# A change to a kernel

A Trainium2 kernel in raw Bass. Each change is traced through the code before it is run; then its result is given, and at the end why.

## The inputs

From the reference program:

~~~python
kernel_name = 'mk_prb_d1_jaxref_r8_7fb352'
~~~

The reference program's inputs, by name, type and shape:

~~~text
L0_attn_x: float32 [4, 1024, 128]
L0_attn_ln1_w: float32 [128]
L0_attn_ln1_b: float32 [128]
L0_attn_wqkv_w: float32 [128, 384]
L0_attn_wg_w: float32 [128, 128]
L0_attn_wo_w: float32 [128, 128]
L0_attn_gn_w: float32 [2]
L0_attn_gn_b: float32 [2]
L0_attn_ln2_w: float32 [128]
L0_attn_ln2_b: float32 [128]
L0_attn_w1_w: float32 [128, 128]
L0_attn_w1_b: float32 [128]
L0_attn_w2_w: float32 [128, 128]
L0_attn_w2_b: float32 [128]
L0_ffn_Wfc_s: float32 [128, 512]
L0_ffn_bfc_s: float32 [512]
L0_ffn_Wproj_s: float32 [512, 128]
L0_ffn_bproj_s: float32 [128]
L0_ffn_Wr: float32 [128, 8]
L0_ffn_Wfc: float32 [8, 128, 512]
L0_ffn_bfc: float32 [8, 512]
L0_ffn_Wproj: float32 [8, 512, 128]
L0_ffn_bproj: float32 [8, 128]
~~~

## The kernel

This version passes the check below. Parts that the changes do not touch are left out, as marked.

~~~python
from contextlib import ExitStack
import numpy as np
import concourse.bass as bass
from concourse import mybir
ALU = mybir.AluOpType
ACT = mybir.ActivationFunctionType
AX = mybir.AxisListType
F32 = mybir.dt.float32
I32 = mybir.dt.int32
P = 128
B, S, D = 4, 1024, 128
TILES = B * S // P
GROUPS = TILES // 4
TB = S // P
NH, HD, ROT = 2, 64, 32
E, HID = 8, 512
HC = HID // P
EPS = 1e-5
BLOCKS = TILES * 2 // 4 + 2
RT = 4 * BLOCKS
NBH = B * NH
def constants():
# ... lines 23 to 28 left out
    scale = base[None, :] ** ((t.astype(np.float64) - S // 2) / 512.0)[:, None]
    scale = np.concatenate((scale, scale), axis=-1)
# ... lines 31 to 54 left out
def pipeline(eng, outer, inner, stages):
    longest = max(lag for lag, _ in stages)
    filled = (longest + 1) // inner + 1
    def step(o, i):
        for lag, fn in stages:
            oo, ii = o + (i - lag) // inner, (i - lag) % inner
            if not isinstance(oo, int) or 0 <= oo < outer:
                fn(oo, ii)
    for o in range(filled):
        for i in range(inner):
            step(o, i)
    if outer - filled == 1:
        filled, o = outer, outer - 1
        for i in range(inner):
            step(o, i)
    if filled < outer:
        with eng.Fori(filled, outer) as o:
            for i in range(inner):
                step(o, i)
    for i in range(longest):
        step(outer, i)
def by_group(fn):
    return lambda b, u: fn(2 * b + u // 4) if u % 4 == 3 else None
def by_sequence(fn):
    return lambda b, u: fn(b) if u == TB - 1 else None
def wait(eng, sem, n):
    if not isinstance(n, int) or n > 0:
        eng.wait_ge(sem, n)
def build(nc, a, const, cols, out):
    with ExitStack() as ctx:
        def sb(name, shape, dt=F32):
            return ctx.enter_context(nc.sbuf_tensor(name, shape, dt))
        def sem(name):
            return ctx.enter_context(nc.semaphore(name))
        bank = [ctx.enter_context(nc.psum_tensor(f"bank{i}", [P, 512], F32)) for i in range(2)]
        pair = ctx.enter_context(nc.psum_tensor("bank2_3", [P, 2, 512], F32))
        bank += [pair[:, 0, :], pair[:, 1, :]]
        bank += [ctx.enter_context(nc.psum_tensor(f"bank{i}", [P, 512], F32)) for i in range(4, 8)]
        slots_x = nc.dram_tensor("slots_x", (RT * P, D), F32, kind="Internal").ap()
        slots_y = nc.dram_tensor("slots_y", (RT * P, D), F32, kind="Internal").ap()
        cst = sb("cst", [P, const.shape[1]])
        C = {k: cst[:, lo:hi] for k, (lo, hi) in cols.items()}
        ident, ones = C["ident"], C["ones"]
# ... lines 98 to 104 left out
        wr = sb("wr", [P, E])
# ... lines 106 to 109 left out
        vec = sb("vec", [P, 48])
# ... lines 111 to 114 left out
        R_FC, R_FCS, R_L1W, R_L1B, R_L2W, R_L2B, R_W1B = 0, 32, 36, 37, 38, 39, 40
        N_ROWS = 41
        x_all = sb("x_all", [P, TILES, D])
        xn_all = sb("xn_all", [P, TILES, D])
        xnT = sb("xnT", [P, TILES * P])
        hT = sb("hT", [P, TILES * P])
        gate_all = sb("gate_all", [P, TILES * P])
        y2_all = gate_all[:, :].rearrange("p (t d) -> p t d", d=D)
        ret_all = sb("ret_all", [P, TILES * P])
        stats = sb("stats", [P, 2, 4, 6])
        mv = sb("mv", [P, 2, 4, 2])
        ve = sb("ve", [P, 2, 4])
        ra, rb, rc = sb("ra", [P, 2, 4]), sb("rb", [P, 2, 4]), sb("rc", [P, 4])
        xr, hr = sb("xr", [P, 2, 4, D]), sb("hr", [P, 2, 4, D])
        tr = sb("tr", [P, 2, 512])
        work = sb("work", [P, 4096])
# ... lines 131 to 136 left out
        ys = sb("ys", [P, 2, 4, D])
        zeros = sb("zeros", [P, 256])
        raw = work[:, 0:1536].rearrange("p (r n) -> p r n", r=4)
        qk = work[:, 1536:2560].rearrange("p (r n) -> p r n", r=4)
        rt1_r, rt2_r = sb("rt1", [P, 2, 2, NH, ROT]), sb("rt2", [P, 2, 2, NH, ROT])
        vd = work[:, 2560:3072].rearrange("p (r n) -> p r n", r=4)
        kT = sb("kT", [P, 4, P])
        qT = sb("qT", [P, 4, P])
        stm = work[:, 3072:4096].rearrange("p (r h n) -> p r h n", r=4, h=NH)
        rs = sb("rs", [P, 4, D])
        yg = sb("yg", [P, 4, 2, D])
        ob = wfc[:, 3072:4096].rearrange("p (r u n) -> p r u n", r=2, u=4)
# ... lines 149 to 162 left out
        gsum, gsq, gnm, gva, gvb, gna, gnc = (sb(n, [P, B]) for n in ("gsum", "gsq", "gnm", "gva", "gvb", "gna", "gnc"))
        squares = wproj[:, 0:2048].rearrange("p (r n) -> p r n", r=2)
        yn_r = wproj[:, 2048:3072].rearrange("p (r n) -> p r n", r=2)
        yT, zT, aT = (wfc[:, j * 1024:(j + 1) * 1024].rearrange("p (r n) -> p r n", r=2) for j in range(3))
        gT = sb("gT", [E, 2, 512])
        names = """tables_in cst_in vec_in win_in wr_in wshared_in wexp_in watt_in zero_in x_in0 x_in1 xn_kept0 xn_kept1 zeroed pre_pe pre_act ve_ready r_ready
            xn_done tr_ready xnt_done ht_done lg_ready link_v link_p mask_ready rank_ready dd_ready ex_ready idx_ready off_ready scattered
            fc_ready gs_done proj_ready acc_done xs_in0 xs_in1 xt_ready xt_copied h_ready hs_copied ht2_ready hb_done gelu_done y_ready
            ys_done st_done0 st_done1 roped vd_done qkt_ready st_ready state_ready o_ready gath0 gath1 gath2 gath3 combined gsum_ready
# ... lines 172 to 177 left out
        x_d = a["L0_attn_x"].rearrange("b (t p) d -> p (b t) d", p=P)
# ... lines 179 to 181 left out
        def _(sp):
            def sp_wait(sem, n):
                wait(sp, sem, n)
                if not isinstance(n, int):
                    sp.sem_inc(s["sp_passed"], 1)
            def load_x(o, i):
                n, t = 16 * o, 8 * o + 4 * i
                sp_wait(s[f"x_in{i}"], n)
                sp.dma_start(x_all[:, bass.ds(t, 4), :], x_d[:, bass.ds(t, 4), :]).then_inc(s[f"x_in{i}"], 16)
            def keep_xn(o, i):
                done, n, t = 2 * o + i + 1, 16 * o, 8 * o + 4 * i
                sp_wait(s["xn_done"], done)
                sp_wait(s[f"xn_kept{i}"], n)
                sp.dma_start(xn_all[:, bass.ds(t, 4), :], xr[:, i, :, :]).then_inc(s[f"xn_kept{i}"], 16)
            load_x(0, 0)
            late = cols["ropec"][0]
            sp.dma_start(cst[:, 0:late], const[:, 0:late]).then_inc(s["cst_in"], 16)
            load_x(0, 1)
            for i, v in enumerate((a["L0_attn_ln1_w"], a["L0_attn_ln1_b"], a["L0_attn_ln2_w"], a["L0_attn_ln2_b"], a["L0_attn_w1_b"])):
                sp.dma_start(rows[R_L1W + i:R_L1W + i + 1, :], one_row(v)).then_inc(s["vec_in"], 16)
            sp.dma_start(rows[R_FC:R_FC + E * HC, :], a["L0_ffn_bfc"].rearrange("e (c p) -> (e c) p", p=P)).then_inc(s["vec_in"], 16)
            sp.dma_start(rows[R_FCS:R_FCS + HC, :], a["L0_ffn_bfc_s"].rearrange("(c p) -> c p", p=P)).then_inc(s["vec_in"], 16)
            sp.dma_start(out_rows[0:1, :], one_row(a["L0_attn_w2_b"])).then_inc(s["vec_in"], 16)
            sp.dma_start(out_rows[1:2, :], one_row(a["L0_ffn_bproj_s"])).then_inc(s["vec_in"], 16)
            sp.dma_start(gn_rows[:, 0:1], a["L0_attn_gn_w"].rearrange("(n o) -> n o", o=1)).then_inc(s["vec_in"], 16)
            sp.dma_start(gn_rows[:, 1:2], a["L0_attn_gn_b"].rearrange("(n o) -> n o", o=1)).then_inc(s["vec_in"], 16)
            sp.dma_start(wr[:, :], a["L0_ffn_Wr"]).then_inc(s["wr_in"], 16)
            pipeline(sp, 4, 2, [(0, lambda o, i: load_x(o, i) if not isinstance(o, int) or o else None), (2, keep_xn)])
            sp.wait_ge(s["zero_in"], 1)
            sp.dma_start(slots_x.rearrange("(p q n) d -> p q (n d)", p=P, n=2), zeros[:, :].unsqueeze(1).broadcast_to([P, RT // 2, 256])).then_inc(s["zeroed"], 16)
            sp.dma_start(wfc_s[:, :], a["L0_ffn_Wfc_s"]).then_inc(s["wshared_in"], 16)
            sp.dma_start(wproj_s[:, :, :], a["L0_ffn_Wproj_s"].rearrange("(c p) d -> p c d", p=P)).then_inc(s["wshared_in"], 16)
            sp.dma_start(wg[:, :], a["L0_attn_wg_w"]).then_inc(s["wshared_in"], 16)
            sp.dma_start(wfc[:, :].rearrange("p (e n) -> p e n", e=E), a["L0_ffn_Wfc"].rearrange("e p n -> p e n")).then_inc(s["wexp_in"], 16)
# ... lines 216 to 223 left out
            def load_slots(o, i):
                read, n, q = 8 * o + 4 * i - 4, 16 * o, 2 * o + i
                sp_wait(s["xt_ready"], read)
                sp_wait(s[f"xs_in{i}"], n)
                sp.dma_start(xin[:, i, :, :], slots_x.rearrange("(q u p) d -> q p u d", u=4, p=P)[bass.ds(q, 1)].rearrange("q p u d -> p (q u) d")).then_inc(s[f"xs_in{i}"], 16)
            def store_slots(o, i):
                done, n, q = 8 * o + 4 * i + 4, 16 * o, 2 * o + i
                sp_wait(s["ys_done"], done)
                sp_wait(s[f"st_done{i}"], n)
                sp.dma_start(slots_y.rearrange("(q u p) d -> q p u d", u=4, p=P)[bass.ds(q, 1)].rearrange("q p u d -> p (q u) d"), ys[:, i, :, :]).then_inc(s[f"st_done{i}"], 16)
# ... lines 234 to 236 left out
            def store_out(o, i):
                done, n, t = 2 * o + i + 1, 16 * o, 8 * o + 4 * i
                sp_wait(s["fin_ready"], done)
                sp_wait(s[f"out_done{i}"], n)
                sp.dma_start(out_d[:, bass.ds(t, 4), :], ob[:, i, :, :]).then_inc(s[f"out_done{i}"], 16)
# ... lines 242 to 245 left out
        def _(pe):
# ... lines 247 to 249 left out
            pe.matmul(bank[6][:, 0:D], ones[0:2, 0:P], out_rows[:, :], start=True, stop=True)
            pe.matmul(bank[6][:, D:D + 2], C["heads"][0:NH, :], gn_rows[:, :], start=True, stop=True).then_inc(s["pre_pe"], 1)
            pe.wait_ge(s["wr_in"], 16)
            def p1_transpose(o, i):
                k = 2 * o + i
                pe.wait_ge(s["xn_done"], k + 1)
                wait(pe, s["ht_done"], k - 1)
                for u in range(4):
                    pe.transpose(bank[i][:, u * P:(u + 1) * P], xr[:, i, u, :], ident)
                for u in range(4):
                    last = pe.transpose(bank[2 + i][:, u * P:(u + 1) * P], hr[:, i, u, :], ident)
                last.then_inc(s["tr_ready"], 1)
            def p1_logits(o, i):
                k = 2 * o + i
                pe.wait_ge(s["xnt_done"], k + 1)
                for u in range(4):
                    last = pe.matmul(bank[4][:, bass.ds(k * 4 * E + u * E, E)], tr[:, i, u * P:(u + 1) * P], wr[:, :], start=True, stop=True)
                last.then_inc(s["lg_ready"], 1)
            pipeline(pe, 4, 2, [(0, p1_transpose), (1, p1_logits)])
            def ranks():
                pe.wait_ge(s["mask_ready"], 1)
                pe.matmul(bank[5][:, 0:256], C["before"], ta[:, :, :].rearrange("p t e -> p (t e)"), start=True, stop=True)
                pe.matmul(bank[6][:, 0:256], ones[:, 0:P], ta[:, :, :].rearrange("p t e -> p (t e)"), start=True, stop=True).then_inc(s["rank_ready"], 1)
            def fc(o, i):
                k = 2 * o + i
# ... lines 275 to 294 left out
            def expert(o, i):
                return pe.value_load(off_w[0:1, bass.ds(8 * o + i, 1)], min_val=0, max_val=(E - 1) * HID)
# ... lines 297 to 329 left out
            def take(n):
                wait(pe, s[f"drained{n}"], used[n])
                used[n] += 1
            def project(b, u):
                k = TB * b + u
                take(0)
                pe.matmul(bank[0][:, 0:384], hT[:, k * P:(k + 1) * P], w_in[:, :], start=True, stop=True).then_inc(s["qkv_ready"], 1)
            def qk_transpose(b, u):
                k = TB * b + u
                pe.wait_ge(s["roped"], k + 1)
                take(1)
                for j in range(2):
                    last = pe.transpose(bank[1][:, j * P:(j + 1) * P], qk[:, u % 4, j * P:(j + 1) * P], ident)
                last.then_inc(s["qkt_ready"], 1)
            def scores(b, u):
                k = TB * b + u
                pe.wait_ge(s["drained1"], k + 1)
                take(2)
                for h in range(NH):
                    hp = slice(h * HD, (h + 1) * HD)
                    last = pe.matmul(pair[:, h, 0:P], kT[hp, u % 4, :], qT[hp, u % 4, :], start=True, stop=True)
                last.then_inc(s["st_ready"], 1)
                pe.wait_ge(s["vd_done"], k + 1)
                take(4)
                pe.matmul(bank[4][:, 0:D], qk[:, u % 4, P:2 * P], vd[:, u % 4, :], start=(u == 0), stop=True, skip_group_check=True).then_inc(s["state_ready"], 1)
            def outputs(b, u):
                k = TB * b + u
                pe.wait_ge(s["drained2"], k + 1)
                wait(pe, s["drained4"], k)
                take(5)
                if u > 0:
                    pe.matmul(bank[5][:, 0:P], rs[:, (u - 1) % 4, :], qT[:, u % 4, :], start=True, stop=False, skip_group_check=True)
                for h in range(NH):
                    hp = slice(h * HD, (h + 1) * HD)
                    last = pe.matmul(bank[5][hp, 0:P], vd[:, u % 4, hp], stm[:, u % 4, h, :], start=(u == 0), stop=True, skip_group_check=True)
                last.then_inc(s["o_ready"], 1)
            def norm_sum(b, src, ready, done):
                pe.wait_ge(s[ready], b + 1)
                take(7)
                pe.matmul(bank[7][:, 0:1], C["head"], src[:, b:b + 1], start=True, stop=True).then_inc(s[done], 1)
# ... lines 370 to 381 left out
            def w1_mm(k):
                pe.wait_ge(s["drained6"], 2 * k + 2)
                take(7)
                pe.matmul(bank[7][:, :], w1[:, :], zT[:, k % 2, :], start=True, stop=True).then_inc(s["m1_ready"], 1)
                take(7)
                for v in range(4):
                    last = pe.transpose(bank[7][0:E, v * P:(v + 1) * P], gate[:, 4 * k + v, :], ident)
                last.then_inc(s["tg_ready"], 1)
            def w2_mm(k):
                take(7)
                for v in range(4):
                    pe.matmul(bank[7][:, v * P:(v + 1) * P], aT[:, k % 2, v * P:(v + 1) * P], w2[:, :], start=True, stop=False)
                    last = pe.matmul(bank[7][:, v * P:(v + 1) * P], gT[:, k % 2, v * P:(v + 1) * P], bproj[:, :], start=False, stop=True)
                last.then_inc(s["m2_ready"], 1)
            pipeline(pe, B, TB, [(0, project), (2, qk_transpose), (4, outputs), (3, scores),
                                 (5, by_sequence(lambda b: norm_sum(b, gsum, "gsum_ready", "gtot_ready"))),
                                 (7, by_sequence(lambda b: norm_sum(b, gsq, "gsq_ready", "gtot2_ready"))),
                                 (14, by_group(wo_mm)), (16, by_group(z_transpose)), (17, by_group(w1_mm)), (18, by_group(w2_mm))])
        @block.scalar
        def _(act):
            act.wait_ge(s["pre_pe"], 1)
            act.activation(vec[:, 0:N_ROWS], bank[5][:, 0:N_ROWS], ACT.Copy)
            act.activation(out_bias[:, :], bank[6][:, 0:D], ACT.Copy)
            act.activation(gn[:, :], bank[6][:, D:D + 2], ACT.Copy).then_inc(s["pre_act"], 1)
            act.wait_ge(s["pre_act"], 1)
            def p1_copy(o, i):
                k = 2 * o + i
                act.wait_ge(s["tr_ready"], k + 1)
                wait(act, s["lg_ready"], k - 1)
                act.activation(tr[:, i, :], bank[i][:, :], ACT.Copy).then_inc(s["xnt_done"], 1)
                act.activation(xnT[:, bass.ds(k * 512, 512)], bank[i][:, :], ACT.Copy)
                act.activation(hT[:, bass.ds(k * 512, 512)], bank[2 + i][:, :], ACT.Identity, bias=vec[:, R_L1B:R_L1B + 1], scale=vec[:, R_L1W:R_L1W + 1]).then_inc(s["ht_done"], 1)
            pipeline(act, 4, 2, [(0, p1_copy)])
            act.wait_ge(s["dd_ready"], 1)
            act.activation(g2[:, :], dd[:, :], ACT.Exp).then_inc(s["ex_ready"], 1)
            def shared_gelu(o, i):
                k = 2 * o + i
                wait(act, s["proj_ready"], k - 1)
                for c in range(HC):
                    act.wait_ge(s["fc_ready"], HC * k + c + 1)
                    act.activation(gs[:, i, c, :], bank[c][:, :], ACT.Gelu_apprx_tanh, bias=vec[:, R_FCS + c:R_FCS + c + 1]).then_inc(s["gs_done"], 1)
# ... lines 423 to 426 left out
            def xt_copy(o, i):
                k = 8 * o + i
                act.wait_ge(s["xt_ready"], k + 1)
                wait(act, s["h_ready"], k - 1)
                act.activation(xts[:, i % 2, :], bank[0][:, 0:P], ACT.Copy).then_inc(s["xt_copied"], 1)
            def h_copy(o, i):
                k = 8 * o + i
                act.wait_ge(s["h_ready"], k + 1)
                wait(act, s["ht2_ready"], k - 1)
                act.activation(hs[:, i % 2, :], bank[1 + i % 2][:, :], ACT.Copy).then_inc(s["hs_copied"], 1)
# ... lines 437 to 440 left out
                act.activation(gt[:, i % 2, :], hb[:, i % 2, :], ACT.Gelu_apprx_tanh).then_inc(s["gelu_done"], 1)
            pipeline(act, RT // 8, 8, [(0, xt_copy), (1, h_copy), (2, gelu)])
            act.wait_ge(s["rs_zero"], 1)
            def qkv_copy(b, u):
                k = TB * b + u
                act.wait_ge(s["qkv_ready"], k + 1)
                wait(act, s["roped"], k - 3)
                wait(act, s["vd_done"], k - 3)
                act.activation(raw[:, u % 4, :], bank[0][:, 0:384], ACT.Copy).then_inc(s["drained0"], 1)
            def kt_copy(b, u):
                k = TB * b + u
                act.wait_ge(s["qkt_ready"], k + 1)
                wait(act, s["o_ready"], k - 3)
                act.activation(qT[:, u % 4, :], bank[1][:, 0:P], ACT.Copy)
                act.activation(kT[:, u % 4, :], bank[1][:, P:2 * P], ACT.Copy).then_inc(s["drained1"], 1)
            def r_copy(b, u):
                k = TB * b + u
                act.wait_ge(s["state_ready"], k + 1)
                wait(act, s["o_ready"], k - 2)
                for h in range(NH):
                    hp = slice(h * HD, (h + 1) * HD)
                    last = act.activation(rs[hp, u % 4, hp], bank[4][hp, hp], ACT.Copy)
                last.then_inc(s["drained4"], 1)
            def norm_first(b):
                act.wait_ge(s["drained5"], TB * (b + 1))
                wait(act, s["gsq_ready"], b)
                act.activation(squares[:, 0, :], ret_all[:, b * S:(b + 1) * S], ACT.Copy, accum_out=gsum[:, b:b + 1]).then_inc(s["gsum_ready"], 1)
            def norm_second(b):
                act.wait_ge(s["gmean_ready"], b + 1)
                act.activation(squares[:, 1, :], ret_all[:, b * S:(b + 1) * S], ACT.Square, bias=gnm[:, b:b + 1], accum_out=gsq[:, b:b + 1]).then_inc(s["gsq_ready"], 1)
# ... lines 471 to 475 left out
            def z_copy(k):
                act.wait_ge(s["t2_ready"], k + 1)
                wait(act, s["m1_ready"], k - 1)
                act.activation(zT[:, k % 2, :], bank[6][:, :], ACT.Identity, bias=vec[:, R_L2B:R_L2B + 1], scale=vec[:, R_L2W:R_L2W + 1]).then_inc(s["drained6"], 1)
            def ffn_gelu(k):
                act.wait_ge(s["m1_ready"], k + 1)
                wait(act, s["m2_ready"], k - 1)
                act.activation(aT[:, k % 2, :], bank[7][:, :], ACT.Gelu, bias=vec[:, R_W1B:R_W1B + 1]).then_inc(s["drained7"], 1)
                act.wait_ge(s["tg_ready"], k + 1)
                act.activation(gT[:, k % 2, :], bank[7][0:E, :], ACT.Copy).then_inc(s["drained7"], 1)
            pipeline(act, B, TB, [(0, qkv_copy), (2, kt_copy), (3, r_copy), (5, by_sequence(norm_first)), (6, by_sequence(norm_second)),
                                  (13, by_group(yn)), (16, by_group(z_copy)), (17, by_group(ffn_gelu))])
        @block.gpsimd
        def _(pool):
            pool.memset(zeros[:, :], 0.0).then_inc(s["zero_in"], 1)
            pool.memset(rs[:, :, :], 0.0).then_inc(s["rs_zero"], 1)
            pool.wait_ge(s["cst_in"], 16)
            chain = [0]
            def link(ins):
                chain[0] += 1
                ins.then_inc(s["link_p"], 1)
                pool.wait_ge(s["link_p"], chain[0])
            def rsqrt(o, i):
                k = 2 * o + i
                n = 5 * k
                pool.wait_ge(s["ve_ready"], k + 1)
                wait(pool, s["xn_done"], k - 1)
                v = mv[:, i, :, 1]
                steps = (
                    lambda: pool.tensor_tensor(ra[:, i, :], ve[:, i, :], C["mhalf"][:, 0:4], ALU.pow),
                    lambda: pool.tensor_tensor(rb[:, i, :], v, ra[:, i, :], ALU.mult),
                    lambda: pool.tensor_tensor(rb[:, i, :], rb[:, i, :], ra[:, i, :], ALU.mult),
                    lambda: pool.tensor_tensor(rc[:, :], rb[:, i, :], C["eps"], ALU.add),
                    lambda: pool.tensor_tensor(rb[:, i, :], rc[:, :], C["mhalf"][:, 0:4], ALU.pow),
                )
                for j, f in enumerate(steps):
                    f().then_inc(s["rsq"], 1)
                    pool.wait_ge(s["rsq"], n + j + 1)
                pool.tensor_tensor(rb[:, i, :], rb[:, i, :], ra[:, i, :], ALU.mult).then_inc(s["r_ready"], 1)
            pipeline(pool, 4, 2, [(0, rsqrt)])
            pool.wait_ge(s["idx_ready"], 1)
            for i in range(2):
                pool.wait_ge(s[f"xn_kept{i}"], 16 * 4)
            pool.wait_ge(s["zeroed"], 16)
            for t in range(TILES):
                for idx in (idx1, idx2):
                    pool.indirect_dma_start(out=slots_x, out_offset=bass.IndirectOffsetOnAxis(ap=idx[:, t:t + 1], axis=0),
                                            in_=xn_all[:, t, :], in_offset=None).then_inc(s["scattered"], 16)
            def norms_after(t):
                if t % TB == 7 and TB < t <= TB * (B + 1):
                    b = t // TB - 1
                    pool.wait_ge(s["gve_ready"], b + 1)
                    pool.tensor_tensor(gvb[:, b:b + 1], gva[:, b:b + 1], C["mhalf"][:, 0:1], ALU.pow).then_inc(s["gr_ready"], 1)
                if t % 4 == 2 and 0 <= (t - 18) // 4 < GROUPS:
                    k = (t - 18) // 4
                    pool.wait_ge(s["ve2_ready"], k + 1)
                    pool.tensor_tensor(ra[:, k % 2, :], ve[:, k % 2, :], C["mhalf"][:, 0:4], ALU.pow).then_inc(s["r2_ready"], 1)
            for i in range(2):
                pool.wait_ge(s[f"st_done{i}"], 16 * BLOCKS // 2)
            pool.wait_ge(s["tables_in"], 16)
            for t in range(TILES):
# ... lines 537 to 539 left out
                for j, idx in enumerate((idx1, idx2)):
                    pool.indirect_dma_start(out=yg[:, t % 4, j, :], out_offset=None, in_=slots_y,
                                            in_offset=bass.IndirectOffsetOnAxis(ap=idx[:, t:t + 1], axis=0)).then_inc(s[f"gath{t % 4}"], 16)
                pool.wait_ge(s["drained0"], t + 1)
                if t >= 4:
                    pool.wait_ge(s["o_ready"], t - 3)
                pool.tensor_tensor(vd[:, t % 4, :].rearrange("p (h d) -> p h d", h=NH), raw[:, t % 4, 256:384].rearrange("p (h d) -> p h d", h=NH),
                                   deck[:, u, :].unsqueeze(2).broadcast_to([P, NH, HD]), ALU.mult).then_inc(s["vd_done"], 1)
                norms_after(t)
            for t in range(TILES, TILES + 16):
                norms_after(t)
        @block.vector
        def _(dve):
            chain = [0]
            def link(ins):
                chain[0] += 1
                ins.then_inc(s["link_v"], 1)
                dve.wait_ge(s["link_v"], chain[0])
            def moments(x4, i, k, stat, aggr, ready):
                for u in range(4):
                    last = dve.bn_stats(stats[:, i, u, :], x4(u))
                last.then_inc(s[stat], 1)
                dve.wait_ge(s[stat], k + 1)
                dve.sem_inc(s["stats_landed"], 1)
                for u in range(4):
                    last = dve.bn_aggr(mv[:, i, u, :], stats[:, i, u, :])
                last.then_inc(s[aggr], 1)
                dve.wait_ge(s[aggr], k + 1)
                dve.tensor_scalar(ve[:, i, :], mv[:, i, :, 1], EPS, None, ALU.add).then_inc(s[ready], 1)
            def p1_moments(o, i):
                k = 2 * o + i
                dve.wait_ge(s[f"x_in{i}"], 16 * (o + 1))
                moments(lambda u: x_all[:, bass.ds(4 * k + u, 1), :].rearrange("p t d -> p (t d)"), i, k, "st1", "ag1", "ve_ready")
            def p1_norm(o, i):
                k = 2 * o + i
                dve.wait_ge(s["r_ready"], k + 1)
                wait(dve, s[f"xn_kept{i}"], 16 * o)
                wait(dve, s["tr_ready"], k - 1)
                for r, ring in ((ra, xr), (rb, hr)):
                    for u in range(4):
                        last = dve.tensor_scalar(ring[:, i, u, :], x_all[:, bass.ds(4 * k + u, 1), :].rearrange("p t d -> p (t d)"),
                                                 mv[:, i, u, 0:1], r[:, i, u:u + 1], ALU.subtract, ALU.mult)
                last.then_inc(s["xn_done"], 1)
            pipeline(dve, 4, 2, [(0, p1_moments), (1, p1_norm)])
            em8 = C["em8"].unsqueeze(1).broadcast_to([P, TILES, E])
            wide = lambda m: m[:, :].unsqueeze(2).broadcast_to([P, TILES, E])
            by_e = lambda m: m.rearrange("p t e -> p e t")
            dve.wait_ge(s["lg_ready"], GROUPS)
            link(dve.tensor_copy(lg[:, :, :].rearrange("p t e -> p (t e)"), bank[4][:, 0:256]))
            for m, oh in ((m1, oh1), (m2, oh2)):
# ... lines 590 to 679 left out
            dve.sem_inc(s["mish_steps"], 1)
            pipeline(dve, RT // 8, 8, [(0, add_bias), (2, y_out), (0, mish)])
            def rope(b, u):
                k = TB * b + u
                dve.wait_ge(s["drained0"], k + 1)
                wait(dve, s["state_ready"], k - 3)
                src = raw[:, u % 4, 0:256].rearrange("p (s h d) -> p s h d", s=2, h=NH)
                dst = qk[:, u % 4, :].rearrange("p (s h d) -> p s h d", s=2, h=NH)
                rt1, rt2 = rt1_r[:, u % 2], rt2_r[:, u % 2]
                wait(dve, s["roped"], k - 1)
                over = lambda m, n: m.unsqueeze(2).broadcast_to([P, 2, NH, n])
                dve.tensor_tensor(rt1[:, :, :, :], src[:, :, :, 0:ROT], over(ropec[:, u, :, :], ROT), ALU.mult)
                dve.tensor_tensor(rt2[:, :, :, 0::2], src[:, :, :, 1:ROT:2], over(ropes[:, u, :, 0::2], ROT // 2), ALU.mult)
                dve.tensor_tensor(rt2[:, :, :, 1::2], src[:, :, :, 0:ROT:2], over(ropes[:, u, :, 1::2], ROT // 2), ALU.mult).then_inc(s["rot_parts"], 1)
                dve.tensor_copy(dst[:, :, :, ROT:HD], src[:, :, :, ROT:HD])
                dve.wait_ge(s["rot_parts"], k + 1)
                dve.tensor_tensor(dst[:, :, :, 0:ROT], rt1[:, :, :, :], rt2[:, :, :, :], ALU.add).then_inc(s["roped"], 1)
# ... lines 697 to 702 left out
            def ret_out(b, u):
                k = TB * b + u
                dve.wait_ge(s["o_ready"], k + 1)
                dve.tensor_tensor(ret_all[:, k * P:(k + 1) * P], bank[5][:, 0:P], decq[:, u, :], ALU.mult).then_inc(s["drained5"], 1)
# ... lines 707 to 729 left out
            def y_mul(k):
                dve.wait_ge(s["yn_done"], k + 1)
                wait(dve, s["wo_ready"], k - 1)
                dve.tensor_tensor(yT[:, k % 2, :], yn_r[:, k % 2, :], gate_all[:, k * 512:(k + 1) * 512], ALU.mult).then_inc(s["yt_done"], 1)
# ... lines 734 to 746 left out
            def final(k):
# ... lines 748 to 751 left out
                dve.wait_ge(s["fin_ready"], k + 1)
                dve.sem_inc(s["drained7"], 1)
            dve.wait_ge(s["tables_in"], 16)
            pipeline(dve, B, TB, [(0, rope), (3, mask), (4, ret_out), (2, combine), (5, by_sequence(norm_mean)), (7, by_sequence(norm_var)), (8, by_sequence(norm_scale)),
                                  (13, by_group(y_mul)), (14, by_group(y2)), (15, by_group(z0)), (18, by_group(final))])
_INS = ["L0_attn_x", "L0_attn_ln1_w", "L0_attn_ln1_b", "L0_attn_wqkv_w", "L0_attn_wg_w", "L0_attn_wo_w", "L0_attn_gn_w", "L0_attn_gn_b",
        "L0_attn_ln2_w", "L0_attn_ln2_b", "L0_attn_w1_w", "L0_attn_w1_b", "L0_attn_w2_w", "L0_attn_w2_b", "L0_ffn_Wfc_s", "L0_ffn_bfc_s",
        "L0_ffn_Wproj_s", "L0_ffn_bproj_s", "L0_ffn_Wr", "L0_ffn_Wfc", "L0_ffn_bfc", "L0_ffn_Wproj", "L0_ffn_bproj"]
def kernel(**inputs):
# ... lines 761 to 764 left out
    for name in _INS:
        arrays[name] = np.ascontiguousarray(inputs[name])
        args[name] = nc.dram_tensor(name, arrays[name].shape, F32, kind="ExternalInput").ap()
    parts, cols, at = constants(), {}, 0
# ... lines 769 to 772 left out
    const = nc.dram_tensor("const", arrays["const"].shape, F32, kind="ExternalInput").ap()
    out = nc.dram_tensor("out", (B, S, D), F32, kind="ExternalOutput").ap()
# ... lines 775 to 777 left out
~~~

## The check

Each version is built for the chip and then run in the instruction-level simulator with its race detector on. The run must end, and the outputs must be finite and agree with the reference within bounds. A version can fail by a data race, a semaphore race, a deadlock, NaN or inf, wrong values, a read of memory that it has not written, or a refusal by the build. The simulator fills memory that was never written with NaN and refuses most reads of bytes that still belong to an earlier tile. The race detector takes semaphore waits and drains, with what follows from them, as order. Queue order serves between TensorE's matmuls and transposes, except in the row-tile case below; on another engine it does not order a compute instruction's write after an earlier compute instruction's read, whatever the distance. It also counts as data races, when nothing orders them, two engines on one PSUM bank and 32-partition quadrant, reads included; two matmuls from different row tiles of one tiling mode into one bank and quadrant; and two Pool instructions in which different Q7 cores both read or both write the same 16 partitions, the cores being counted from each operand's start partition. A wait on an engine's compute instruction covers its earlier compute instructions. Most reads of SBUF or PSUM bytes last written under another tensor's name are refused, padding included.

## Change 1, to the kernel above

~~~diff
--- before.py
+++ after.py
@@ -73,6 +73,8 @@
                 step(o, i)
     for i in range(longest):
         step(outer, i)
+def groups(eng, stages):
+    pipeline(eng, 1, GROUPS, [(lag, lambda o, i, fn=fn: fn(i)) for lag, fn in stages])
 def by_group(fn):
     return lambda b, u: fn(2 * b + u // 4) if u % 4 == 3 else None
 def by_sequence(fn):
@@ -121,10 +123,10 @@
         gate_all = sb("gate_all", [P, TILES * P])
         y2_all = gate_all[:, :].rearrange("p (t d) -> p t d", d=D)
         ret_all = sb("ret_all", [P, TILES * P])
-        stats = sb("stats", [P, 2, 4, 6])
-        mv = sb("mv", [P, 2, 4, 2])
-        ve = sb("ve", [P, 2, 4])
-        ra, rb, rc = sb("ra", [P, 2, 4]), sb("rb", [P, 2, 4]), sb("rc", [P, 4])
+        stats = sb("stats", [P, 4, 4, 6])
+        mv = sb("mv", [P, 4, 4, 2])
+        ve = sb("ve", [P, 4, 4])
+        ra, rb, rc = sb("ra", [P, 4, 4]), sb("rb", [P, 4, 4]), sb("rc", [P, 4])
         xr, hr = sb("xr", [P, 2, 4, D]), sb("hr", [P, 2, 4, D])
         tr = sb("tr", [P, 2, 512])
         work = sb("work", [P, 4096])
@@ -137,12 +139,12 @@
         ys = sb("ys", [P, 2, 4, D])
         zeros = sb("zeros", [P, 256])
         raw = work[:, 0:1536].rearrange("p (r n) -> p r n", r=4)
-        qk = work[:, 1536:2560].rearrange("p (r n) -> p r n", r=4)
+        qk = work[:, 1536:3584].rearrange("p (r n) -> p r n", r=8)
         rt1_r, rt2_r = sb("rt1", [P, 2, 2, NH, ROT]), sb("rt2", [P, 2, 2, NH, ROT])
-        vd = work[:, 2560:3072].rearrange("p (r n) -> p r n", r=4)
-        kT = sb("kT", [P, 4, P])
-        qT = sb("qT", [P, 4, P])
-        stm = work[:, 3072:4096].rearrange("p (r h n) -> p r h n", r=4, h=NH)
+        kT = work[:, 3584:4096].rearrange("p (r n) -> p r n", r=4)
+        vd = hr[:, :, :, :].rearrange("p r u n -> p (r u) n")
+        qT = tr[:, :, :].rearrange("p r (u n) -> p (r u) n", n=P)
+        stm = ys[:, :, :, :].rearrange("p r (u h) n -> p (r u) h n", h=NH)
         rs = sb("rs", [P, 4, D])
         yg = sb("yg", [P, 4, 2, D])
         ob = wfc[:, 3072:4096].rearrange("p (r u n) -> p r u n", r=2, u=4)
@@ -165,7 +167,8 @@
         yn_r = wproj[:, 2048:3072].rearrange("p (r n) -> p r n", r=2)
         yT, zT, aT = (wfc[:, j * 1024:(j + 1) * 1024].rearrange("p (r n) -> p r n", r=2) for j in range(3))
         gT = sb("gT", [E, 2, 512])
-        names = """tables_in cst_in vec_in win_in wr_in wshared_in wexp_in watt_in zero_in x_in0 x_in1 xn_kept0 xn_kept1 zeroed pre_pe pre_act ve_ready r_ready
+        names = """x_in2 xn_kept2 x_in3 xn_kept3 x_in4 xn_kept4 x_in5 xn_kept5 x_in6 xn_kept6 x_in7 xn_kept7
+            tables_in cst_in vec_in win_in wr_in wshared_in wexp_in watt_in zero_in x_in0 x_in1 xn_kept0 xn_kept1 zeroed pre_pe pre_act ve_ready r_ready
             xn_done tr_ready xnt_done ht_done lg_ready link_v link_p mask_ready rank_ready dd_ready ex_ready idx_ready off_ready scattered
             fc_ready gs_done proj_ready acc_done xs_in0 xs_in1 xt_ready xt_copied h_ready hs_copied ht2_ready hb_done gelu_done y_ready
             ys_done st_done0 st_done1 roped vd_done qkt_ready st_ready state_ready o_ready gath0 gath1 gath2 gath3 combined gsum_ready
@@ -184,19 +187,13 @@
                 wait(sp, sem, n)
                 if not isinstance(n, int):
                     sp.sem_inc(s["sp_passed"], 1)
-            def load_x(o, i):
-                n, t = 16 * o, 8 * o + 4 * i
-                sp_wait(s[f"x_in{i}"], n)
-                sp.dma_start(x_all[:, bass.ds(t, 4), :], x_d[:, bass.ds(t, 4), :]).then_inc(s[f"x_in{i}"], 16)
-            def keep_xn(o, i):
-                done, n, t = 2 * o + i + 1, 16 * o, 8 * o + 4 * i
-                sp_wait(s["xn_done"], done)
-                sp_wait(s[f"xn_kept{i}"], n)
-                sp.dma_start(xn_all[:, bass.ds(t, 4), :], xr[:, i, :, :]).then_inc(s[f"xn_kept{i}"], 16)
-            load_x(0, 0)
+            def load_x(k):
+                sp.dma_start(x_all[:, 4 * k:4 * k + 4, :], x_d[:, 4 * k:4 * k + 4, :]).then_inc(s[f"x_in{k}"], 16)
+            load_x(0)
             late = cols["ropec"][0]
             sp.dma_start(cst[:, 0:late], const[:, 0:late]).then_inc(s["cst_in"], 16)
-            load_x(0, 1)
+            for k in range(1, GROUPS):
+                load_x(k)
             for i, v in enumerate((a["L0_attn_ln1_w"], a["L0_attn_ln1_b"], a["L0_attn_ln2_w"], a["L0_attn_ln2_b"], a["L0_attn_w1_b"])):
                 sp.dma_start(rows[R_L1W + i:R_L1W + i + 1, :], one_row(v)).then_inc(s["vec_in"], 16)
             sp.dma_start(rows[R_FC:R_FC + E * HC, :], a["L0_ffn_bfc"].rearrange("e (c p) -> (e c) p", p=P)).then_inc(s["vec_in"], 16)
@@ -206,7 +203,9 @@
             sp.dma_start(gn_rows[:, 0:1], a["L0_attn_gn_w"].rearrange("(n o) -> n o", o=1)).then_inc(s["vec_in"], 16)
             sp.dma_start(gn_rows[:, 1:2], a["L0_attn_gn_b"].rearrange("(n o) -> n o", o=1)).then_inc(s["vec_in"], 16)
             sp.dma_start(wr[:, :], a["L0_ffn_Wr"]).then_inc(s["wr_in"], 16)
-            pipeline(sp, 4, 2, [(0, lambda o, i: load_x(o, i) if not isinstance(o, int) or o else None), (2, keep_xn)])
+            for k in range(GROUPS):
+                sp.wait_ge(s["xn_done"], k + 1)
+                sp.dma_start(xn_all[:, 4 * k:4 * k + 4, :], xr[:, k % 2, :, :]).then_inc(s[f"xn_kept{k}"], 16)
             sp.wait_ge(s["zero_in"], 1)
             sp.dma_start(slots_x.rearrange("(p q n) d -> p q (n d)", p=P, n=2), zeros[:, :].unsqueeze(1).broadcast_to([P, RT // 2, 256])).then_inc(s["zeroed"], 16)
             sp.dma_start(wfc_s[:, :], a["L0_ffn_Wfc_s"]).then_inc(s["wshared_in"], 16)
@@ -250,8 +249,8 @@
             pe.matmul(bank[6][:, 0:D], ones[0:2, 0:P], out_rows[:, :], start=True, stop=True)
             pe.matmul(bank[6][:, D:D + 2], C["heads"][0:NH, :], gn_rows[:, :], start=True, stop=True).then_inc(s["pre_pe"], 1)
             pe.wait_ge(s["wr_in"], 16)
-            def p1_transpose(o, i):
-                k = 2 * o + i
+            def p1_transpose(k):
+                i = k % 2
                 pe.wait_ge(s["xn_done"], k + 1)
                 wait(pe, s["ht_done"], k - 1)
                 for u in range(4):
@@ -259,13 +258,13 @@
                 for u in range(4):
                     last = pe.transpose(bank[2 + i][:, u * P:(u + 1) * P], hr[:, i, u, :], ident)
                 last.then_inc(s["tr_ready"], 1)
-            def p1_logits(o, i):
-                k = 2 * o + i
+            def p1_logits(k):
                 pe.wait_ge(s["xnt_done"], k + 1)
                 for u in range(4):
-                    last = pe.matmul(bank[4][:, bass.ds(k * 4 * E + u * E, E)], tr[:, i, u * P:(u + 1) * P], wr[:, :], start=True, stop=True)
+                    at = 4 * k + u
+                    last = pe.matmul(bank[4][:, at * E:(at + 1) * E], xnT[:, at * P:(at + 1) * P], wr[:, :], start=True, stop=True)
                 last.then_inc(s["lg_ready"], 1)
-            pipeline(pe, 4, 2, [(0, p1_transpose), (1, p1_logits)])
+            groups(pe, [(0, p1_transpose), (1, p1_logits)])
             def ranks():
                 pe.wait_ge(s["mask_ready"], 1)
                 pe.matmul(bank[5][:, 0:256], C["before"], ta[:, :, :].rearrange("p t e -> p (t e)"), start=True, stop=True)
@@ -339,7 +338,7 @@
                 pe.wait_ge(s["roped"], k + 1)
                 take(1)
                 for j in range(2):
-                    last = pe.transpose(bank[1][:, j * P:(j + 1) * P], qk[:, u % 4, j * P:(j + 1) * P], ident)
+                    last = pe.transpose(bank[1][:, j * P:(j + 1) * P], qk[:, u % 8, j * P:(j + 1) * P], ident)
                 last.then_inc(s["qkt_ready"], 1)
             def scores(b, u):
                 k = TB * b + u
@@ -347,21 +346,21 @@
                 take(2)
                 for h in range(NH):
                     hp = slice(h * HD, (h + 1) * HD)
-                    last = pe.matmul(pair[:, h, 0:P], kT[hp, u % 4, :], qT[hp, u % 4, :], start=True, stop=True)
+                    last = pe.matmul(pair[:, h, 0:P], kT[hp, u % 4, :], qT[hp, u % 8, :], start=True, stop=True)
                 last.then_inc(s["st_ready"], 1)
                 pe.wait_ge(s["vd_done"], k + 1)
                 take(4)
-                pe.matmul(bank[4][:, 0:D], qk[:, u % 4, P:2 * P], vd[:, u % 4, :], start=(u == 0), stop=True, skip_group_check=True).then_inc(s["state_ready"], 1)
+                pe.matmul(bank[4][:, 0:D], qk[:, u % 8, P:2 * P], vd[:, u % 8, :], start=(u == 0), stop=True, skip_group_check=True).then_inc(s["state_ready"], 1)
             def outputs(b, u):
                 k = TB * b + u
                 pe.wait_ge(s["drained2"], k + 1)
                 wait(pe, s["drained4"], k)
                 take(5)
                 if u > 0:
-                    pe.matmul(bank[5][:, 0:P], rs[:, (u - 1) % 4, :], qT[:, u % 4, :], start=True, stop=False, skip_group_check=True)
+                    pe.matmul(bank[5][:, 0:P], rs[:, (u - 1) % 4, :], qT[:, u % 8, :], start=True, stop=False, skip_group_check=True)
                 for h in range(NH):
                     hp = slice(h * HD, (h + 1) * HD)
-                    last = pe.matmul(bank[5][hp, 0:P], vd[:, u % 4, hp], stm[:, u % 4, h, :], start=(u == 0), stop=True, skip_group_check=True)
+                    last = pe.matmul(bank[5][hp, 0:P], vd[:, u % 8, hp], stm[:, u % 4, h, :], start=(u == 0), stop=True, skip_group_check=True)
                 last.then_inc(s["o_ready"], 1)
             def norm_sum(b, src, ready, done):
                 pe.wait_ge(s[ready], b + 1)
@@ -393,10 +392,10 @@
                     pe.matmul(bank[7][:, v * P:(v + 1) * P], aT[:, k % 2, v * P:(v + 1) * P], w2[:, :], start=True, stop=False)
                     last = pe.matmul(bank[7][:, v * P:(v + 1) * P], gT[:, k % 2, v * P:(v + 1) * P], bproj[:, :], start=False, stop=True)
                 last.then_inc(s["m2_ready"], 1)
-            pipeline(pe, B, TB, [(0, project), (2, qk_transpose), (4, outputs), (3, scores),
-                                 (5, by_sequence(lambda b: norm_sum(b, gsum, "gsum_ready", "gtot_ready"))),
-                                 (7, by_sequence(lambda b: norm_sum(b, gsq, "gsq_ready", "gtot2_ready"))),
-                                 (14, by_group(wo_mm)), (16, by_group(z_transpose)), (17, by_group(w1_mm)), (18, by_group(w2_mm))])
+            pipeline(pe, B, TB, [(0, project), (3, qk_transpose), (6, outputs), (4, scores),
+                                 (8, by_sequence(lambda b: norm_sum(b, gsum, "gsum_ready", "gtot_ready"))),
+                                 (10, by_sequence(lambda b: norm_sum(b, gsq, "gsq_ready", "gtot2_ready"))),
+                                 (17, by_group(wo_mm)), (19, by_group(z_transpose)), (20, by_group(w1_mm)), (22, by_group(w2_mm))])
         @block.scalar
         def _(act):
             act.wait_ge(s["pre_pe"], 1)
@@ -404,14 +403,11 @@
             act.activation(out_bias[:, :], bank[6][:, 0:D], ACT.Copy)
             act.activation(gn[:, :], bank[6][:, D:D + 2], ACT.Copy).then_inc(s["pre_act"], 1)
             act.wait_ge(s["pre_act"], 1)
-            def p1_copy(o, i):
-                k = 2 * o + i
+            def p1_copy(k):
                 act.wait_ge(s["tr_ready"], k + 1)
-                wait(act, s["lg_ready"], k - 1)
-                act.activation(tr[:, i, :], bank[i][:, :], ACT.Copy).then_inc(s["xnt_done"], 1)
-                act.activation(xnT[:, bass.ds(k * 512, 512)], bank[i][:, :], ACT.Copy)
-                act.activation(hT[:, bass.ds(k * 512, 512)], bank[2 + i][:, :], ACT.Identity, bias=vec[:, R_L1B:R_L1B + 1], scale=vec[:, R_L1W:R_L1W + 1]).then_inc(s["ht_done"], 1)
-            pipeline(act, 4, 2, [(0, p1_copy)])
+                act.activation(xnT[:, k * 512:(k + 1) * 512], bank[k % 2][:, :], ACT.Copy).then_inc(s["xnt_done"], 1)
+                act.activation(hT[:, k * 512:(k + 1) * 512], bank[2 + k % 2][:, :], ACT.Identity, bias=vec[:, R_L1B:R_L1B + 1], scale=vec[:, R_L1W:R_L1W + 1]).then_inc(s["ht_done"], 1)
+            groups(act, [(0, p1_copy)])
             act.wait_ge(s["dd_ready"], 1)
             act.activation(g2[:, :], dd[:, :], ACT.Exp).then_inc(s["ex_ready"], 1)
             def shared_gelu(o, i):
@@ -441,6 +437,7 @@
                 act.activation(gt[:, i % 2, :], hb[:, i % 2, :], ACT.Gelu_apprx_tanh).then_inc(s["gelu_done"], 1)
             pipeline(act, RT // 8, 8, [(0, xt_copy), (1, h_copy), (2, gelu)])
             act.wait_ge(s["rs_zero"], 1)
+            act.wait_ge(s["mish_steps"], 8 * GROUPS + 1)
             def qkv_copy(b, u):
                 k = TB * b + u
                 act.wait_ge(s["qkv_ready"], k + 1)
@@ -450,8 +447,9 @@
             def kt_copy(b, u):
                 k = TB * b + u
                 act.wait_ge(s["qkt_ready"], k + 1)
-                wait(act, s["o_ready"], k - 3)
-                act.activation(qT[:, u % 4, :], bank[1][:, 0:P], ACT.Copy)
+                wait(act, s["o_ready"], k - 7)
+                wait(act, s["st_ready"], k - 3)
+                act.activation(qT[:, u % 8, :], bank[1][:, 0:P], ACT.Copy)
                 act.activation(kT[:, u % 4, :], bank[1][:, P:2 * P], ACT.Copy).then_inc(s["drained1"], 1)
             def r_copy(b, u):
                 k = TB * b + u
@@ -483,8 +481,8 @@
                 act.activation(aT[:, k % 2, :], bank[7][:, :], ACT.Gelu, bias=vec[:, R_W1B:R_W1B + 1]).then_inc(s["drained7"], 1)
                 act.wait_ge(s["tg_ready"], k + 1)
                 act.activation(gT[:, k % 2, :], bank[7][0:E, :], ACT.Copy).then_inc(s["drained7"], 1)
-            pipeline(act, B, TB, [(0, qkv_copy), (2, kt_copy), (3, r_copy), (5, by_sequence(norm_first)), (6, by_sequence(norm_second)),
-                                  (13, by_group(yn)), (16, by_group(z_copy)), (17, by_group(ffn_gelu))])
+            pipeline(act, B, TB, [(0, qkv_copy), (3, kt_copy), (4, r_copy), (7, by_sequence(norm_first)), (9, by_sequence(norm_second)),
+                                  (15, by_group(yn)), (19, by_group(z_copy)), (21, by_group(ffn_gelu))])
         @block.gpsimd
         def _(pool):
             pool.memset(zeros[:, :], 0.0).then_inc(s["zero_in"], 1)
@@ -495,39 +493,32 @@
                 chain[0] += 1
                 ins.then_inc(s["link_p"], 1)
                 pool.wait_ge(s["link_p"], chain[0])
-            def rsqrt(o, i):
-                k = 2 * o + i
-                n = 5 * k
+            def rsqrt(k):
+                i = k % 4
                 pool.wait_ge(s["ve_ready"], k + 1)
-                wait(pool, s["xn_done"], k - 1)
-                v = mv[:, i, :, 1]
-                steps = (
-                    lambda: pool.tensor_tensor(ra[:, i, :], ve[:, i, :], C["mhalf"][:, 0:4], ALU.pow),
-                    lambda: pool.tensor_tensor(rb[:, i, :], v, ra[:, i, :], ALU.mult),
-                    lambda: pool.tensor_tensor(rb[:, i, :], rb[:, i, :], ra[:, i, :], ALU.mult),
-                    lambda: pool.tensor_tensor(rc[:, :], rb[:, i, :], C["eps"], ALU.add),
-                    lambda: pool.tensor_tensor(rb[:, i, :], rc[:, :], C["mhalf"][:, 0:4], ALU.pow),
-                )
-                for j, f in enumerate(steps):
-                    f().then_inc(s["rsq"], 1)
-                    pool.wait_ge(s["rsq"], n + j + 1)
+                wait(pool, s["xn_done"], k - 3)
+                link(pool.tensor_tensor(ra[:, i, :], ve[:, i, :], C["mhalf"][:, 0:4], ALU.pow))
+                link(pool.tensor_tensor(rb[:, i, :], mv[:, i, :, 1], ra[:, i, :], ALU.mult))
+                link(pool.tensor_tensor(rb[:, i, :], rb[:, i, :], ra[:, i, :], ALU.mult))
+                link(pool.tensor_tensor(rc[:, :], rb[:, i, :], C["eps"], ALU.add))
+                link(pool.tensor_tensor(rb[:, i, :], rc[:, :], C["mhalf"][:, 0:4], ALU.pow))
                 pool.tensor_tensor(rb[:, i, :], rb[:, i, :], ra[:, i, :], ALU.mult).then_inc(s["r_ready"], 1)
-            pipeline(pool, 4, 2, [(0, rsqrt)])
+            groups(pool, [(0, rsqrt)])
             pool.wait_ge(s["idx_ready"], 1)
-            for i in range(2):
-                pool.wait_ge(s[f"xn_kept{i}"], 16 * 4)
+            for k in range(GROUPS):
+                pool.wait_ge(s[f"xn_kept{k}"], 16)
             pool.wait_ge(s["zeroed"], 16)
             for t in range(TILES):
                 for idx in (idx1, idx2):
                     pool.indirect_dma_start(out=slots_x, out_offset=bass.IndirectOffsetOnAxis(ap=idx[:, t:t + 1], axis=0),
                                             in_=xn_all[:, t, :], in_offset=None).then_inc(s["scattered"], 16)
             def norms_after(t):
-                if t % TB == 7 and TB < t <= TB * (B + 1):
-                    b = t // TB - 1
+                if t % TB == 2 and t >= 18 and t // TB - 2 < B:
+                    b = t // TB - 2
                     pool.wait_ge(s["gve_ready"], b + 1)
                     pool.tensor_tensor(gvb[:, b:b + 1], gva[:, b:b + 1], C["mhalf"][:, 0:1], ALU.pow).then_inc(s["gr_ready"], 1)
-                if t % 4 == 2 and 0 <= (t - 18) // 4 < GROUPS:
-                    k = (t - 18) // 4
+                if t % 4 == 2 and 0 <= (t - 22) // 4 < GROUPS:
+                    k = (t - 22) // 4
                     pool.wait_ge(s["ve2_ready"], k + 1)
                     pool.tensor_tensor(ra[:, k % 2, :], ve[:, k % 2, :], C["mhalf"][:, 0:4], ALU.pow).then_inc(s["r2_ready"], 1)
             for i in range(2):
@@ -541,12 +532,12 @@
                     pool.indirect_dma_start(out=yg[:, t % 4, j, :], out_offset=None, in_=slots_y,
                                             in_offset=bass.IndirectOffsetOnAxis(ap=idx[:, t:t + 1], axis=0)).then_inc(s[f"gath{t % 4}"], 16)
                 pool.wait_ge(s["drained0"], t + 1)
-                if t >= 4:
-                    pool.wait_ge(s["o_ready"], t - 3)
-                pool.tensor_tensor(vd[:, t % 4, :].rearrange("p (h d) -> p h d", h=NH), raw[:, t % 4, 256:384].rearrange("p (h d) -> p h d", h=NH),
+                if t >= 8:
+                    pool.wait_ge(s["o_ready"], t - 7)
+                pool.tensor_tensor(vd[:, t % 8, :].rearrange("p (h d) -> p h d", h=NH), raw[:, t % 4, 256:384].rearrange("p (h d) -> p h d", h=NH),
                                    deck[:, u, :].unsqueeze(2).broadcast_to([P, NH, HD]), ALU.mult).then_inc(s["vd_done"], 1)
                 norms_after(t)
-            for t in range(TILES, TILES + 16):
+            for t in range(TILES, TILES + 24):
                 norms_after(t)
         @block.vector
         def _(dve):
@@ -560,27 +551,24 @@
                     last = dve.bn_stats(stats[:, i, u, :], x4(u))
                 last.then_inc(s[stat], 1)
                 dve.wait_ge(s[stat], k + 1)
-                dve.sem_inc(s["stats_landed"], 1)
                 for u in range(4):
                     last = dve.bn_aggr(mv[:, i, u, :], stats[:, i, u, :])
                 last.then_inc(s[aggr], 1)
                 dve.wait_ge(s[aggr], k + 1)
                 dve.tensor_scalar(ve[:, i, :], mv[:, i, :, 1], EPS, None, ALU.add).then_inc(s[ready], 1)
-            def p1_moments(o, i):
-                k = 2 * o + i
-                dve.wait_ge(s[f"x_in{i}"], 16 * (o + 1))
-                moments(lambda u: x_all[:, bass.ds(4 * k + u, 1), :].rearrange("p t d -> p (t d)"), i, k, "st1", "ag1", "ve_ready")
-            def p1_norm(o, i):
-                k = 2 * o + i
+            def p1_moments(k):
+                dve.wait_ge(s[f"x_in{k}"], 16)
+                moments(lambda u: x_all[:, 4 * k + u, :], k % 4, k, "st1", "ag1", "ve_ready")
+            def p1_norm(k):
                 dve.wait_ge(s["r_ready"], k + 1)
-                wait(dve, s[f"xn_kept{i}"], 16 * o)
+                if k >= 2:
+                    dve.wait_ge(s[f"xn_kept{k - 2}"], 16)
                 wait(dve, s["tr_ready"], k - 1)
                 for r, ring in ((ra, xr), (rb, hr)):
                     for u in range(4):
-                        last = dve.tensor_scalar(ring[:, i, u, :], x_all[:, bass.ds(4 * k + u, 1), :].rearrange("p t d -> p (t d)"),
-                                                 mv[:, i, u, 0:1], r[:, i, u:u + 1], ALU.subtract, ALU.mult)
+                        last = dve.tensor_scalar(ring[:, k % 2, u, :], x_all[:, 4 * k + u, :], mv[:, k % 4, u, 0:1], r[:, k % 4, u:u + 1], ALU.subtract, ALU.mult)
                 last.then_inc(s["xn_done"], 1)
-            pipeline(dve, 4, 2, [(0, p1_moments), (1, p1_norm)])
+            groups(dve, [(0, p1_moments), (2, p1_norm)])
             em8 = C["em8"].unsqueeze(1).broadcast_to([P, TILES, E])
             wide = lambda m: m[:, :].unsqueeze(2).broadcast_to([P, TILES, E])
             by_e = lambda m: m.rearrange("p t e -> p e t")
@@ -682,9 +670,9 @@
             def rope(b, u):
                 k = TB * b + u
                 dve.wait_ge(s["drained0"], k + 1)
-                wait(dve, s["state_ready"], k - 3)
+                wait(dve, s["state_ready"], k - 7)
                 src = raw[:, u % 4, 0:256].rearrange("p (s h d) -> p s h d", s=2, h=NH)
-                dst = qk[:, u % 4, :].rearrange("p (s h d) -> p s h d", s=2, h=NH)
+                dst = qk[:, u % 8, :].rearrange("p (s h d) -> p s h d", s=2, h=NH)
                 rt1, rt2 = rt1_r[:, u % 2], rt2_r[:, u % 2]
                 wait(dve, s["roped"], k - 1)
                 over = lambda m, n: m.unsqueeze(2).broadcast_to([P, 2, NH, n])
@@ -752,8 +740,10 @@
                 dve.wait_ge(s["fin_ready"], k + 1)
                 dve.sem_inc(s["drained7"], 1)
             dve.wait_ge(s["tables_in"], 16)
-            pipeline(dve, B, TB, [(0, rope), (3, mask), (4, ret_out), (2, combine), (5, by_sequence(norm_mean)), (7, by_sequence(norm_var)), (8, by_sequence(norm_scale)),
-                                  (13, by_group(y_mul)), (14, by_group(y2)), (15, by_group(z0)), (18, by_group(final))])
+            for i in range(2):
+                dve.wait_ge(s[f"st_done{i}"], 16 * BLOCKS // 2)
+            pipeline(dve, B, TB, [(1, rope), (5, mask), (7, ret_out), (2, combine), (8, by_sequence(norm_mean)), (10, by_sequence(norm_var)), (11, by_sequence(norm_scale)),
+                                  (16, by_group(y_mul)), (18, by_group(y2)), (19, by_group(z0)), (22, by_group(final))])
 _INS = ["L0_attn_x", "L0_attn_ln1_w", "L0_attn_ln1_b", "L0_attn_wqkv_w", "L0_attn_wg_w", "L0_attn_wo_w", "L0_attn_gn_w", "L0_attn_gn_b",
         "L0_attn_ln2_w", "L0_attn_ln2_b", "L0_attn_w1_w", "L0_attn_w1_b", "L0_attn_w2_w", "L0_attn_w2_b", "L0_ffn_Wfc_s", "L0_ffn_bfc_s",
         "L0_ffn_Wproj_s", "L0_ffn_bproj_s", "L0_ffn_Wr", "L0_ffn_Wfc", "L0_ffn_bfc", "L0_ffn_Wproj", "L0_ffn_bproj"]
~~~

### Trace

1. Hunks in order.
- `groups()` is new: `pipeline(eng, 1, GROUPS, ...)`.
- `stats`, `mv`, `ve`, `ra`, `rb` grow to four slots.
- `qk` becomes 8 slots of `work`; `kT` moves into `work`, `vd` into `hr`, `qT` into `tr`, `stm` into `ys`.
- Twelve semaphores are added (`x_in2..7`, `xn_kept2..7`).
- SP: all x loads are issued without waits; the kept copies become an unrolled loop.
- PE phase 1: unrolled; logits read `xnT` instead of `tr`.
- PE attention: slots `u % 8`, lags 0, 3, 6, 4, 8, 10, 17, 19, 20, 22.
- ACT: `tr` copy dropped, wait on `mish_steps`, waits in `kt_copy`, lags 0, 3, 4, 7, 9, 15, 19, 21.
- Pool: `rsqrt` over four slots with `link`, `vd` slots mod 8, later `norms_after`.
- DVE: `stats_landed` removed from `moments`, phase-1 lags 0 and 2, `st_done` waits, `rope` wait `k - 7`, attention lags 1, 5, 7, 2, 8, 10, 11, 16, 18, 19, 22.

2. Does `groups` run every stage? With outer 1, inner 8 and longest lag 2, `filled = 3 // 8 + 1 = 1`. Slots 0..7 run with o = 0. The tail runs `step(1, i)`, where lag 2 gives oo = 0, ii = 6 and 7, and lag 0 gives oo = 1, which is skipped. Each k from 0 to 7 is called once, and `fn=fn` binds each stage.

3. Phase-1 rings. At k = 4, `bn_aggr` overwrites `mv[:, 0]`, which `p1_norm(0)` read. On DVE `p1_norm(0)` sits at slot 2 and `p1_moments(4)` at slot 4. The `dve.wait_ge(s[stat], k + 1)` waits for the later `bn_stats`, which covers earlier DVE instructions, so the read is done. Pool's reads of `mv` and `ve` slot 0 precede `r_ready` = 1, which `p1_norm(0)` waited for. Pool's rewrite of `ra`, `rb` waits `xn_done` >= k - 3 = 1. `rc` is guarded by `link`.

4. Phase-1 transfers. `xr` slot 0 is rewritten at k = 2 after `xn_kept0` = 16, and after `tr_ready` >= 1, which covers PE's reads of `xr` and `hr`. Each load has its own semaphore, so no wait can be met by another DMA's partial count. The logits read `xnT` after `xnt_done` >= k + 1, which ACT increments on that very write. Banks `i` and `2 + i` are refilled only after `ht_done` >= k - 1.

5. New homes of the attention rings.
- `vd` in `hr`: the last printed readers are phase-1 transposes, ahead on PE of the project that leads to `drained0`, for which Pool waits.
- `stm` in `ys`: DVE waits both `st_done` at 16 * 9 before its pipeline.
- `qT` in `tr`: ACT adds `mish_steps` >= 65; the body of `mish` is left out, so its total cannot be formed here.

6. Eight-slot reuse. At k = 8, `kt_copy` writes `qT` slot 0 after `o_ready` >= 1: outputs(0), which follows scores(0) on PE. `kT` slot 0 at k = 4 waits `st_ready` >= 1. `rope(8)` waits `state_ready` >= 1. Pool at t = 8 waits `o_ready` >= 1. Every overwritten slot has its last reader named by a wait.

7. The lag changes must leave no circular wait. Let T be the pipeline slot; every engine runs its slots in program order. The longest lag is 22 on PE and DVE and 21 on ACT, so `filled` is 3, `outer - filled == 1`, and all is unrolled. Placement:
- PE: project(T), qk_transpose(T-3), outputs(T-6), scores(T-4); norm sums at 15 + 8b and 17 + 8b; `wo_mm` 20 + 4k, `z_transpose` 22 + 4k, `w1_mm` 23 + 4k, `w2_mm` 25 + 4k.
- ACT: qkv_copy(T), kt_copy(T-3), r_copy(T-4); norms at 14 + 8b and 16 + 8b; `yn` 18 + 4k, `z_copy` 22 + 4k, `ffn_gelu` 24 + 4k.
- DVE: rope(T-1), mask(T-5), ret_out(T-7), combine(T-2); norms at 15, 17, 18 + 8b; `y_mul` 19, `y2` 21, `z0` 22, `final` 25, each + 4k.
- Pool: the group norm at 18 + 8b, the second at 22 + 4k.

8. Main chain: scores(k) at T = k + 4 needs kt_copy(k) at T = k + 3; outputs(k) at k + 6 needs mask(k) at k + 5; ret_out(k) at k + 7. Each producer is earlier. The norm chain for b = 0 runs 14 (ACT), 15 (PE, DVE), 16 (ACT), 17 (PE, DVE), 18 (Pool, DVE, ACT), with nothing pointing forward in the printed lines.

9. Now `w1_mm(0)` on PE at T = 23. It waits `drained6` >= 2; `z_copy(0)` at ACT T = 22 supplies the second. Then `take(7)`, the matmul with `m1_ready`, and a second `take(7)` before the gate transposes. Who satisfies that second take? `take` waits for `used[7]`, the number of earlier uses of bank 7, the matmul just issued included. That use is drained by `act.activation(aT[...], bank[7]...).then_inc(s["drained7"], 1)` in `ffn_gelu(0)`.

10. Where is `ffn_gelu(0)`? ACT lag 21 with u = 3 gives T = 24. At T = 24 ACT first executes `qkv_copy` for k = 24: `act.wait_ge(s["qkv_ready"], 25)`. The 25th increment comes from project(24), PE's first stage of T = 24, behind the whole of T = 23 on PE. PE is still inside T = 23, in `w1_mm(0)`. So PE waits for `ffn_gelu(0)`, ACT stands before it in `qkv_copy(24)`, and that waits for PE. In the version before, `w1_mm` and `ffn_gelu` both had lag 17, so both fell at T = 20, and ACT's `qkv_copy(20)` was fed by project(20) earlier in PE's same slot.

11. Could another increment release the second take? Bank 7 uses on PE up to there: sums for b = 0 at T = 15 and 17, the first sum for b = 1 at T = 23 (listed before `w1_mm`), then the `w1_mm` matmul. That is four uses; the second take needs `drained7` = 4. The initial `used` and the drains in `norm_mean` and `norm_var` are in omitted lines. One drain per use gives two for b = 0 and one for norm_mean(1), so three. `norm_var(1)` cannot supply a fourth, since its sum is at PE T = 25. `final(0)` needs `m2_ready`, also from PE T = 25. Nothing printed supplies the fourth. The Trainium skill's big-picture page says each engine has its own instruction stream and meets the others only through semaphores, so ACT cannot step over its blocked wait.

12. Is T = 23 reached? k = 24 is below 32, so project(24) and qkv_copy(24) are real, not skipped. Nothing before it was found to race. Pool and DVE would soon stop too, at `drained0` for k = 24.

13. Weighing: the reused buffers closed as far as the lines are printed, with `mish` unseen. The circular wait between PE's second `take(7)` at slot 23 and ACT's `qkv_copy(24)` at slot 24 does not depend on timing and is met on every schedule. The forecast is a deadlock in the attention pipeline, with no output written.

Verdict before the run: it deadlocks (chance of passing: 4 in 100).

### Result

The version deadlocked.

~~~text
DeadlockException: Deadlock detected!
simulate(): machine quiescent with 17 timeline(s) still parked — deadlock:
  Core 0: ACT waits for PE, PE waits for DVE, DVE waits for ACT.
  The program has branches, so an instruction said to be still to come may never run.
  Core 0: ACT is stuck at I-3063 (EventSemaphore, just before kernel.py:446): qkv_ready (Sem217) is 24 and must be >= 25. PE I-2055 (Matmult, kernel.py:335) would add 1, but comes 4 instructions after I-2050, where PE is stuck; 7 more instructions would add to it.
  Core 0: PE is stuck at I-2050 (Matmult, kernel.py:387): drained7 (Sem212) is 3 and must be >= 4. DVE I-5145 (EventSemaphore, just before kernel.py:725) would add 1, but comes 12 instructions after I-5126, where DVE is stuck; 28 more instructions would add to it.
  Core 0: DVE is stuck at I-5126 (EventSemaphore, just before kernel.py:679): drained0 (Sem206) is 24 and must be >= 25. ACT I-3064 (Activation, kernel.py:446) would add 1, but comes 1 instruction after I-3063, where ACT is stuck; 7 more instructions would add to 
~~~

## Trying a fix

Steps 9 to 11 found this: PE's `drained7` at 3 of 4 is the second `take(7)` of `w1_mm(0)`, ACT's `qkv_ready` at 24 of 25 is `qkv_copy(24)`, and DVE's `drained0` wait follows. `ffn_gelu` needs lag 20, the lag of `w1_mm`.

~~~diff
--- before.py
+++ after.py
@@ -483,5 +483,5 @@
                 act.activation(gT[:, k % 2, :], bank[7][0:E, :], ACT.Copy).then_inc(s["drained7"], 1)
             pipeline(act, B, TB, [(0, qkv_copy), (3, kt_copy), (4, r_copy), (7, by_sequence(norm_first)), (9, by_sequence(norm_second)),
-                                  (15, by_group(yn)), (19, by_group(z_copy)), (21, by_group(ffn_gelu))])
+                                  (15, by_group(yn)), (19, by_group(z_copy)), (20, by_group(ffn_gelu))])
         @block.gpsimd
         def _(pool):
~~~

`ffn_gelu(0)` moves to slot 23, where `project(23)` already feeds `qkv_copy(23)`, and its first drain releases PE's second take. The sum for b = 1 is drained by `norm_mean(1)` in the same DVE slot, before `w1_mm` needs it. `w2_mm` and `final` meet at slot 25, behind `norm_var(1)`. Buffers, counts and space stay the same. The main risk is a race in later slots or left-out lines that the deadlock hid. Chance of passing: 87 in 100.

The patched version passed the check.

The run confirms that `ffn_gelu` at lag 20 lets the pipeline end, free of races and with right values; the patched version was not run on a chip. The patch cures the fault and gives up the change's one-slot distance between `w1_mm` and `ffn_gelu`. Moving `w1_mm` to lag 21 instead would also level them, but was not run. That `norm_mean(1)` drains bank 7, as the forecast says, is a guess at left-out lines.

## Why change 1 failed

A stage that waits in its middle for another engine's drain of its own output needs that drain to stand, on the draining engine, ahead of every wait for work that the waiting engine issues only after its own wait. In the passing kernel both stages had lag 17, and project(20) stood before `w1_mm(0)` in PE's slot, so ACT reached the drain.

The rule comes from the code's waits and the Trainium skill's big-picture page: each engine runs its own instruction stream and synchronizes only through semaphores. A chip would hang too.

The trace in hindsight. The forecast of a deadlock was right. Steps 9 and 10 decided it, and both hold. Step 11 rested on left-out lines, the initial `used` and the drains in `norm_mean` and `norm_var`; the message bears out its count. DVE stopped where step 12 foretold. The message closes its cycle through DVE, since it names a `drained7` increment still to come there; that increment stands behind `drained0` too, which ACT raises only after the wait in `qkv_copy(24)`, so both paths need `project(24)`. Step 5's doubt over `mish_steps` is settled as far as reachability, since ACT passed that wait, and the patched version's pass showed no race on the reused buffers. The trace named no second fault, and none showed.

To carry over. When pipeline lags are changed, find every stage that waits in its middle for another engine's drain of its own output, and check that nothing ahead of this drain on the other engine waits for work that the waiting engine has yet to issue. A drain one slot later than the stage can stand behind such a wait, as it did here.
